# A change to a kernel

A Trainium2 kernel in raw Bass. Each change is traced through the code before it is run; then its result is given, and at the end why.

## The inputs

The reference program's inputs, by name, type and shape:

~~~text
x: float32 [8, 512, 256]
ctx_1024: float32 [8, 64, 256]
mask_BxS2_bf1: bool [8, 64]
mask_Bx1x1xS2_ff1: float32 [8, 1, 1, 64]
mask_SxS2_ik1: int32 [512, 64]
g_xattn: float32 [4]
g_ffn: float32 [4]
L0_xattn_Wq: float32 [256, 256]
L0_xattn_bq: float32 [256]
L0_xattn_Wkv: float32 [256, 512]
L0_xattn_bkv: float32 [512]
L0_xattn_Wo: float32 [256, 256]
L0_xattn_bo: float32 [256]
L0_ffn_gamma_light: float32 [256]
L0_ffn_wq_light: float32 [256, 512]
L0_ffn_wkv_light: float32 [256, 1024]
L0_ffn_wo_light: float32 [512, 256]
L0_ffn_q_routing_token: float32 [256]
L0_ffn_kv_routing_token: float32 [256]
L0_ffn_gamma_heavy: float32 [256]
L0_ffn_wq_heavy: float32 [256, 512]
L0_ffn_wkv_heavy: float32 [1024, 256]
L0_ffn_wo_heavy: float32 [512, 256]
L1_xattn_Wq: float32 [256, 256]
L1_xattn_bq: float32 [256]
L1_xattn_Wk: float32 [256, 256]
L1_xattn_bk: float32 [256]
L1_xattn_Wv: float32 [256, 256]
L1_xattn_bv: float32 [256]
L1_xattn_Wo: float32 [256, 256]
L1_xattn_bo: float32 [256]
L1_ffn_ln_gamma: float32 [256]
L1_ffn_ln_beta: float32 [256]
L1_ffn_fc1_q: int32 [256, 1024]
L1_ffn_fc1_scales: float32 [2, 1024]
L1_ffn_fc1_bias: float32 [1024]
L1_ffn_fc2_q: int32 [1024, 256]
L1_ffn_fc2_scales: float32 [8, 256]
L1_ffn_fc2_bias: float32 [256]
L2_xattn_Wq: float32 [256, 256]
L2_xattn_bq: float32 [256]
L2_xattn_Wk: float32 [256, 256]
L2_xattn_bk: float32 [256]
L2_xattn_Wv: float32 [256, 256]
L2_xattn_bv: float32 [256]
L2_ffn_wf: float32 [256, 256]
L2_ffn_uf: float32 [256, 256]
L2_ffn_bf: float32 [256]
L2_ffn_wi: float32 [256, 256]
L2_ffn_ui: float32 [256, 256]
L2_ffn_bi: float32 [256]
L2_ffn_wc: float32 [256, 256]
L2_ffn_uc: float32 [256, 256]
L2_ffn_bc: float32 [256]
L2_ffn_wo: float32 [256, 256]
L2_ffn_uo: float32 [256, 256]
L2_ffn_bo: float32 [256]
L2_ffn_in_c: float32 [256]
L3_xattn_w_q: float32 [256, 256]
L3_xattn_b_q: float32 [256]
L3_xattn_w_k: float32 [256, 256]
L3_xattn_b_k: float32 [256]
L3_xattn_w_v: float32 [256, 256]
L3_xattn_b_v: float32 [256]
L3_xattn_w_o: float32 [256, 256]
L3_xattn_b_o: float32 [256]
L3_ffn_gate_w: float32 [8, 256]
L3_ffn_rms_w: float32 [256]
L3_ffn_W1: float32 [8, 704, 256]
L3_ffn_W2: float32 [8, 704, 256]
L3_ffn_W3: float32 [8, 256, 704]
~~~

## The kernel

This version passes the check below. Parts that the changes do not touch are left out, as marked.

~~~python
from contextlib import ExitStack
from math import exp
import concourse.bass as bass
from concourse import mybir
import numpy as np
F32 = mybir.dt.float32
BF16 = mybir.dt.bfloat16
I32 = mybir.dt.int32
U8 = mybir.dt.uint8
ALU = mybir.AluOpType
ACT = mybir.ActivationFunctionType
AX_X = mybir.AxisListType.X
P = 128
B, S, D = 8, 512, 256
TB = S // P
NT = B * TB
KD = D // P
SC = 64
# ... lines 19 to 21 left out
G = 4
GR = P // G
# ... lines 24 to 26 left out
NE, DE = 8, 704
KE = -(-DE // P)
HE = DE // 2
# ... lines 30 to 32 left out
def shape_constants():
# ... lines 34 to 36 left out
    row = p % GR
# ... lines 38 to 65 left out
def constant_columns():
    at, cols = 0, {}
# ... lines 68 to 73 left out
CONST_AT, CONST_N = constant_columns()
# ... lines 75 to 85 left out
        self.tensor, self.at, self.end = tensor, first, end
# ... lines 87 to 103 left out
    def mark(self, ins):
        ins.then_inc(self.sem, 1)
        self.k += 1
# ... lines 107 to 111 left out
    def settle(self, back=0):
# ... lines 113 to 116 left out
def flamingo_kernel(nc, T, out, stages):
    ctx = ExitStack()
    with ctx:
# ... lines 120 to 141 left out
        x_all = sb("x_all", [P, NT + TB, D])
        consts = sb("consts", [P, CONST_N])
        ctx2T = sb("ctx2T", [P, KD, B, 2 * SC])
# ... lines 145 to 148 left out
        xn = sb("xn", [P, TB, D])
        xnT = sb("xnT", [P, KD, S])
        stats = sb("stats", [P, TB, 6])
        mean_var = sb("mean_var", [P, TB, 2])
        var_eps = sb("var_eps", [P, TB])
        rstd = sb("rstd", [P, TB])
        moe_small = sb("moe_small", [P, MOE_N])
        PS = ctx.enter_context(nc.psum_tensor("PS", [P, 8, 512], F32))
        def const(name, rows=P):
            at, n = CONST_AT[name]
# ... lines 159 to 167 left out
        x_updated = sem("x_updated")
# ... lines 169 to 176 left out
        for k, name in enumerate(stages):
            s = Names()
            s.name, s.k = name, k
            s.previous = plans[-1] if plans else None
# ... lines 181 to 184 left out
            s.a = Carver(mem, 2 * W_N, 2 * W_N + A_N)
            s.mem = mem
# ... lines 187 to 193 stand in the diff
            s.gate_out = tg[:, 7:8]
            s.gate = tg[:, STAGES.index(name) // 2 + 4 * (STAGES.index(name) % 2):][:, 0:1]
# ... lines 196 to 204 left out
        def dve_layernorm(dve, order, s, i, last_read=None):
# ... lines 206 to 208 left out
            dve.sem_inc(spare, 1)
# ... lines 210 to 212 left out
            dve.tensor_scalar(var_eps[:], mean_var[:, :, 1], LN_EPS, None, ALU.add).then_inc(s.var_ready, 1)
# ... lines 214 to 222 left out
        def ln_variance(dve, order, s):
            order.settle()
            dve.sem_inc(spare, 1)
# ... lines 226 to 228 left out
            dve.tensor_scalar(var_eps[:], mean_var[:, :, 1], LN_EPS, None, ALU.add).then_inc(s.var_ready, 1)
# ... lines 230 to 236 left out
        def stage_start(eng, s):
            if not s.handed:
                eng.wait_ge(x_updated, s.x_before)
            if s.k >= 2:
                eng.wait_ge(sems_cleared, s.k - 1)
                eng.sem_inc(spare, 1)
# ... lines 243 to 246 left out
        def pool_rstd(pool, s, i):
            pool.wait_ge(s.var_ready, i + 1)
            nc.gpsimd.tensor_tensor(rstd[:], var_eps[:], minus_half[:], ALU.pow).then_inc(s.rstd_ready, 1)
# ... lines 250 to 261 left out
        env = Names()
        env.LN_MARKS, env.PS, env.act_copy_xnT, env.const = LN_MARKS, PS, act_copy_xnT, const
        env.ctx2T, env.dve_layernorm, env.ident, env.mean_var = ctx2T, dve_layernorm, ident, mean_var
        env.minus_half, env.nc, env.ones_bf = minus_half, nc, ones_bf
        env.pe_transpose_xn, env.pool_rstd, env.rstd, env.spare = pe_transpose_xn, pool_rstd, rstd, spare
        env.stage_start, env.stats, env.var_eps, env.x_all = stage_start, stats, var_eps, x_all
        env.x_updated, env.xn, env.xnT, env.zeros_ready = x_updated, xn, xnT, zeros_ready
        env.x_loaded = x_loaded
        env.pool_order, env.ln_stats, env.ln_variance, env.ln_apply = pool_order, ln_stats, ln_variance, ln_apply
        def load_x(sp, b):
            sp.dma_start(x_all[:, b * TB:(b + 1) * TB, :], T["x"][b].rearrange("(t p) d -> p t d", p=P)).then_inc(x_loaded[min(b, 2)], 16)
        def clear_sems(sp, k):
# ... lines 274 to 279 stand in the diff
                if k > 0:
                    sp.wait_ge(x_updated, NT * k)
                if k >= 2 and not s.handed:
                    clear_sems(sp, k)
# ... lines 284 to 291 left out
                for later in plans[k + 1:k + 2]:
                    for dst, src in later.first_loads:
                        sp.dma_start(dst, src).then_inc(later.keys_loaded, 16)
                    for dst, src in later.loads:
                        sp.dma_start(dst, src).then_inc(later.weights_loaded, 16)
                    if later.early_sync_program:
                        later.early_sync_program(sp, env, later)
# ... lines 299 to 305 stand in the diff
        @block.gpsimd
        def _(pool):
# ... lines 308 to 315 left out
        def _(act):
# ... lines 317 to 319 left out
            act.dma_start(xn[:], ctx_v).then_inc(ctx_loaded, 16)
# ... lines 321 to 324 left out
            for k in range(KD):
                act.wait_ge(ctx_psum, k + 1)
                src = PS[:, k, :].rearrange("p (b s) -> p b s", s=SC)
                for e in range(2):
                    nc.scalar.activation(ctx2T[:, k, :, e * SC:(e + 1) * SC], src, ACT.Copy).then_inc(ctx_ready, 1)
# ... lines 330 to 333 left out
        def _(dve):
# ... lines 335 to 338 left out
            dve.sem_inc(zeros_ready, 1)
# ... lines 340 to 357 left out
def plan_xattn(s, T, sem, small):
    L = s.name[:2]
    s.rope, s.masked = L == "L0", L in ("L0", "L1")
    take = s.w.take
    s.wq, s.wk, s.wv, s.wo = take(KD, D), take(KD, D), take(KD, D), take(KD, D)
    s.bq, s.bk, s.bv, s.bo = take(KD), take(KD), take(D), take(D)
# ... lines 364 to 384 left out
    s.kT = take(KD, B * SC)
    s.vbd = take(B, D)
    s.max, s.maxT = take(S), take(S)
    take = s.a.take
    s.kbd = take(B, KD, P)
    s.qT = take(3, KD, S)
    s.gbo = take(D)
    s.mean_var, s.var_eps, s.rstd = take(NT, 2), take(NT), take(NT)
# ... lines 393 to 398 stand in the diff
        s.mask_row = take(B * SC // 2).bitcast(BF16)
# ... lines 400 to 407 stand in the diff
        "den_psum", "recip_ready", "o_ready", "y_psum", "biased")}
    s.front = plan_routing(s, T, sem, small) if L == "L3" else None
    s.turns = B + 4 if s.front else B + 2
    s.units = plan_units(s, T, sem, small) if L == "L0" else None
# ... lines 412 to 416 left out
def wait_for(eng, sem, value):
    if not (isinstance(value, int) and value <= 0):
        eng.wait_ge(sem, value)
def all_turns(eng, turn, order=None, marks=0):
# ... lines 421 to 429 left out
    turn(B, 0, ahead=False, drain=True)
BANK_O, BANK_DEN, BANK_M = 4, 5, 6
def xattn_pe(pe, e, s):
    PS, nc = e.PS, e.nc
# ... lines 434 to 442 stand in the diff
            nc.tensor.matmul(PS[:, f, :], e.const("swap"), s.kT[:, f, :], start=True, stop=True)\
                .then_inc(s.sems["swap_psum"], 1)
    def token_values(p):
        wait_for(pe, s.sems["v_ready"], 2 * (p - 1))
        for i in range(2):
            for k in range(KD):
                last = nc.tensor.matmul(PS[:, BANK_O + p % 2, i * D:(i + 1) * D], e.ctx2T[:, k, 2 * p + i, :], s.wv[:, k, :],
# ... lines 450 to 467 left out
    def scores(b, f):
# ... lines 469 to 472 left out
        wait_for(pe, s.sems["exp_ready"], 2 * (b - 1) + f)
# ... lines 474 to 487 stand in the diff
        pe.wait_ge(s.sems["max_ready"], 2 * (b + 1))
        if s.front and b == 0:
            pe.wait_ge(s.sems["v_ready"], B)
        if s.front:
            wait_for(pe, s.sems["recip_ready"], KD * (b - 1) + 1)
        columns = s.max.rearrange("p (c t) -> p t c", t=TB)
        for t in range(TB):
            last = nc.tensor.transpose(PS[:, BANK_DEN if s.front else BANK_M, t * P:(t + 1) * P], columns[:, t, :], e.ident)
        last.then_inc(s.sems["maxT_psum"], 1)
    def scores_of_keys(b, f, after):
        pe.wait_ge(s.sems["maxT_ready"], b + 1)
# ... lines 499 to 505 stand in the diff
        last.then_inc(s.sems["shifted_psum"], 1)
    def values(b, f):
        if b == 0 and f == 0:
            pe.wait_ge(s.sems["v_ready"], B)
        pe.wait_ge(s.sems["exp_ready"], 2 * b + f + 1)
# ... lines 511 to 517 stand in the diff
        wait_for(pe, s.sems["recip_ready"], KD * b + f)
        if s.front:
# ... lines 520 to 525 left out
    def project_out(b, t):
# ... lines 527 to 530 left out
        if t % 2 == 1:
            last.then_inc(s.sems["y_psum"], 1)
# ... lines 533 to 535 left out
    def turn_y(b):
        pe.wait_ge(m.sems["y_ready"], TB * (b + 1))
# ... lines 538 to 558 left out
        nc.tensor.matmul(out, e.const("before"), m.picked[:, TB * NE:(2 * TB + 1) * NE], start=True, stop=False)
# ... lines 560 to 569 left out
    for n in range(s.turns):
        now, before, old, route, place = turn_of(s, n)
# ... lines 572 to 579 left out
        if n + 1 < B:
# ... lines 581 to 586 left out
            wait_for(pe, e.x_updated, s.x_before + TB * (n - 2) if n > 2 else 0)
# ... lines 588 to 605 left out
        def banks_free():
# ... lines 607 to 611 left out
            else:
                wait_for(pe, e.x_updated, s.x_before + TB * min(n - 2, B) if n > 2 else 0)
# ... lines 614 to 649 left out
    u.sum, u.minus_mean, u.ssq, u.rstd, u.n2 = (c.take(NT) for _ in range(5))
# ... lines 651 to 654 left out
    u.sems = {n: sem(f"{s.name}_unit_{n}") for n in ("summed", "mean", "squared", "scaled", "ready", "product", "dot", "dots")}
    u.stored = [sem(f"{s.name}_unit_stored{h}") for h in range(2)]
    return u
def units_sync(sp, e, s):
    u = s.units
    for b in range(EARLY_UNITS):
        if b == 3:
            sp.wait_ge(s.xnT_psum, KD * B)
            sp.wait_ge(u.stored[0], 16)
            sp.dma_start(e.xn[:], u.rows[0]).then_inc(s.next.parts[0].sems["loaded"], 16)
# ... lines 665 to 677 left out
def product(pool, e, u, b):
    pool.wait_ge(u.stored[b % 2], 16 * (b // 2 + 1))
    tiles = u.unit[:, b % 2, :, :]
    e.nc.gpsimd.tensor_tensor(tiles, tiles, u.token.rearrange("p (o d) -> p o d", o=1).broadcast_to([P, TB, D]), ALU.mult)\
        .then_inc(u.sems["product"], 1)
def dots(pool, e, u, b):
    c = slice(b * TB, (b + 1) * TB)
    pool.wait_ge(u.sems["dot"], TB * (b + 1))
# ... lines 686 to 698 stand in the diff
        nc.scalar.activation(e.xnT[:, k, :], PS[:, BANK_M + k, :], ACT.Copy).then_inc(s.xnT_ready, 1)
    def query(b, f):
# ... lines 701 to 703 left out
            wait_for(act, s.sems["swap_psum"], KD * (b + 1))
        nc.scalar.activation(s.raw[:, f, :] if s.rope else s.qT[:, b % 3, f, :], PS[:, BANK_M + f, :], ACT.Identity,
# ... lines 706 to 712 stand in the diff
        nc.scalar.activation(s.maxT, PS[:, BANK_DEN if s.front else BANK_M, :], ACT.Copy).then_inc(s.sems["maxT_ready"], 1)
    m = s.front
# ... lines 715 to 736 left out
    def normalised(b):
# ... lines 738 to 740 left out
        for t in range(TB):
            nc.scalar.activation(m.y_rows[b % Y_BUFS][:, t, 0:D], e.x_all[:, b * TB + t, :], ACT.Identity,
                                 bias=m.shift[:, b % 2, t:t + 1], scale=m.scale[:, b % 2, t:t + 1]).then_inc(m.sems["y_ready"], 1)
    def residual(b):
# ... lines 745 to 749 left out
        act.dma_start(m.T["out"][b * S:(b + 1) * S, :].rearrange("(t p) d -> p t d", p=P),
                      e.x_all[:, b * TB:(b + 1) * TB, :]).then_inc(m.out_stored, 16)
    def apply_norm(b):
        act.wait_ge(m.sems["xn_shift"], b + 1)
        wait_for(act, s.xnT_psum, KD * b)
        for t in range(TB):
            nc.scalar.activation(e.xn[:, t, :], e.x_all[:, b * TB + t, :], ACT.Identity,
                                 bias=m.xn_shift[:, b * TB + t:b * TB + t + 1], scale=s.rstd[:, b * TB + t:b * TB + t + 1]).then_inc(s.ln_ready, 1)
    u = s.units
    def unit_sums(b):
        act.wait_ge(e.x_updated, s.x_before + TB * (b + 1))
# ... lines 761 to 786 left out
    for n in range(s.turns):
        now, before, old, route, place = turn_of(s, n)
# ... lines 789 to 791 left out
        if handed and n == 1:
            act.wait_ge(e.x_updated, s.x_before)
# ... lines 794 to 820 left out
        if route:
            ratios(n - 3)
            copy_ranks(n - 3)
# ... lines 824 to 837 stand in the diff
        order.settle()
        c = slice(b * TB, (b + 1) * TB)
        dve.tensor_scalar(s.var_eps[:, c], s.mean_var[:, c, 1], LN_EPS, None, ALU.add).then_inc(s.var_ready, 1)
    def apply(b):
        dve.wait_ge(s.rstd_ready, b + 1)
# ... lines 843 to 849 stand in the diff
        tail_add(dve, e, handed, 0)
    stats(0)
    if handed:
        tail_sum(dve, e, handed, 1)
    dve.wait_ge(s.keys_loaded, 16 * len(s.first_loads))
    if s.masked:
# ... lines 856 to 865 left out
    dve.wait_ge(s.sems["k_ready"], KD)
# ... lines 867 to 886 left out
    dve.sem_inc(s.sems["keys"], 1)
# ... lines 888 to 913 left out
    def normalise(b, f):
# ... lines 915 to 918 left out
        dve.tensor_tensor(s.o[:, b % 2, f, :], PS[:, BANK_O, :], s.recip, ALU.mult).then_inc(s.sems["o_ready"], 1)
    def add_out(b):
# ... lines 921 to 927 stand in the diff
    if m:
# ... lines 929 to 984 left out
    def norm_stats(b):
        dve.wait_ge(e.x_updated, s.x_before + TB * (b + 1))
# ... lines 987 to 1017 left out
    for n in range(s.turns):
        now, before, old, route, place = turn_of(s, n)
        last = route and n >= B + 2
# ... lines 1021 to 1038 left out
        for b in s.stats_in_turn.get(n, ()):
            stats(b)
# ... lines 1041 to 1043 left out
            place_values(2)
            place_values(3)
# ... lines 1046 to 1051 stand in the diff
            normalise(n - 1, 0)
        if n + 2 < B and not m:
# ... lines 1054 to 1058 left out
def xattn_pool(pool, order, e, s):
    nc = e.nc
    m = s.front
    def xn_scales(b):
        c = slice(b * TB, (b + 1) * TB)
        pool.wait_ge(s.var_ready, b + 1)
        nc.gpsimd.tensor_tensor(s.rstd[:, c], s.var_eps[:, c], e.minus_half[:], ALU.pow).then_inc(s.rstd_ready, 1)
        if m:
            pool.wait_ge(s.rstd_ready, b + 1)
# ... lines 1068 to 1074 stand in the diff
    nc.gpsimd.memset(s.vbd, 0.0).then_inc(s.sems["zeroed"], 1)
    if handed:
        tail_sum_on_pool(pool, e, handed, 2)
        xn_scales(0)
        tail_sum_on_pool(pool, e, handed, 3)
        tail_sum_on_pool(pool, e, handed, 4)
    xn_scales(1)
# ... lines 1082 to 1091 stand in the diff
        order.mark(ins)
        order.settle()
    def norm_powers(b):
        pool.wait_ge(m.sems["norm_var"], b + 1)
        wait_for(pool, m.sems["residual"], TB * (b - 1))
        nc.gpsimd.tensor_tensor(m.rstd[:, b % 2, :, :].rearrange("p c t -> p (c t)"), m.var.rearrange("p c t -> p (c t)"),
                                m.minus_half, ALU.pow).then_inc(m.sems["norm_rstd"], 1)
    def row_ends(b):
        y, par = m.y_rows[b % Y_BUFS], b % 2
        pool.wait_ge(m.sems["share_ready"], b + 1)
        pool.wait_ge(m.sems["y_ready"], TB * (b + 1))
# ... lines 1103 to 1107 left out
        pool.sem_inc(m.sems["meta_ready"], 1)
# ... lines 1109 to 1176 left out
        now, before, old, route, place = turn_of(s, n)
# ... lines 1178 to 1212 left out
    s.sems = {n: sem(f"{s.name}_{n}") for n in (
        "setup", "var2_ready", "rstd2_ready", "hn_ready", "up_psum", "y_ready", "down_psum", "residual")}
    s.looks_ahead = True
    s.pe, s.act, s.dve, s.pool = ffn1_pe, ffn1_act, ffn1_dve, ffn1_pool
def ffn1_pe(pe, e, s):
    PS, nc = e.PS, e.nc
    pe.wait_ge(s.sems["setup"], 1)
    def front(i):
# ... lines 1221 to 1226 left out
                pe.wait_ge(s.sems["y_ready"], KF * i + n - 3)
# ... lines 1228 to 1235 left out
            pe.wait_ge(s.sems["y_ready"], KF * (i + 1))
# ... lines 1237 to 1240 left out
def ffn1_act(act, order, e, s):
    PS, nc = e.PS, e.nc
    act.wait_ge(s.weights_loaded, 16 * len(s.loads))
    def front(i):
# ... lines 1245 to 1254 left out
            nc.scalar.activation(s.yT[:, n, :], PS[:, 2 + n % 4, :], ACT.Silu, bias=s.b1[:, n:n + 1]).then_inc(s.sems["y_ready"], 1)
        front(i + 1)
def ffn1_dve(dve, order, e, s):
    PS = e.PS
# ... lines 1259 to 1264 left out
    def front(i):
        e.dve_layernorm(dve, order, s, i, last_read=(s.sems["residual"], 2 * i))
# ... lines 1267 to 1291 left out
def ffn1_pool(pool, order, e, s):
    nc = e.nc
    pool.wait_ge(s.sems["setup"], 1)
    def front(i):
# ... lines 1296 to 1300 left out
    bias = s.gb2.rearrange("p (o d) -> p o d", o=1).broadcast_to([P, TB, D])
    with pool.Fori(0, B) as i:
        order.turn(i, 1)
        tiles = e.x_all[:, bass.ds(i * TB, TB), :]
# ... lines 1305 to 1314 left out
    s.wq, s.wk, s.wv = take(KD, D), take(KD, D), take(KD, D)
    s.bq, s.bk, s.bv = take(KD), take(KD), take(D)
# ... lines 1317 to 1323 left out
    s.keep, s.bias = take(TB, SC), take(TB, SC)
    s.kT = take(KD, B * SC)
# ... lines 1326 to 1331 left out
    s.probsT = take(TB, P)
    s.sems = {n: sem(f"{s.name}_{n}") for n in (
        "k_psum", "k_ready", "qk_psum", "qk_ready", "v_psum", "v_ready", "setup", "scores", "shifted_ready",
        "exp_ready", "pT_psum", "pT_ready", "out_psum", "scaled")}
    s.pe, s.act, s.dve, s.pool = xattn2_pe, xattn2_act, xattn2_dve, xattn2_pool
def xattn2_pe(pe, e, s):
    PS, nc = e.PS, e.nc
# ... lines 1339 to 1344 left out
    pe.wait_ge(s.sems["k_ready"], KD + 1)
# ... lines 1346 to 1388 left out
    PS, nc = e.PS, e.nc
# ... lines 1390 to 1392 left out
        nc.scalar.activation(s.kT[:, f, :], PS[:, f, :], ACT.Identity, bias=s.bk[:, f:f + 1]).then_inc(s.sems["k_ready"], 1)
# ... lines 1394 to 1411 left out
    PS = e.PS
    dve.wait_ge(s.weights_loaded, 16 * len(s.loads))
    dve.tensor_copy(s.bq_wide, s.bq.rearrange("p (k o) -> p k o", o=1).broadcast_to([P, KD, P])).then_inc(s.sems["k_ready"], 1)
# ... lines 1415 to 1470 left out
    s.wo, s.uo = take(KD, D), take(KD, D)
# ... lines 1472 to 1483 left out
    s.a.at = s.a.end - (NT + TB) * D
    s.own = take(NT, D)
    s.last = take(TB, D)
    s.sems = {n: sem(f"{s.name}_{n}") for n in (
        "gate_psum", "gate_ready", "c_ready", "own_psum", "own_ready", "last_psum", "last_ready", "sum_ready", "pool_sum", "tanh_ready")}
# ... lines 1489 to 1491 left out
    PS, nc = e.PS, e.nc
# ... lines 1493 to 1524 left out
def ffn2_act(act, order, e, s):
    PS, nc = e.PS, e.nc
# ... lines 1527 to 1529 left out
    with act.Fori(0, B) as i:
        act.wait_ge(s.sems["c_ready"], i + 1)
        for g in range(3):
            for m in range(KD):
                act.wait_ge(s.sems["gate_psum"], NG * i + KD * g + m + 1)
                nc.scalar.activation(s.gates[:, g, m, :], PS[:, 2 + KD * g + m, :], ACT.Tanh if g == 2 else ACT.Sigmoid,
                                     bias=s.bg[:, g, m:m + 1]).then_inc(s.sems["gate_ready"], 1)
# ... lines 1537 to 1548 left out
        last = e.PS[:, 2:4, :].rearrange("p b (t d) -> p (b t) d", d=D)
# ... lines 1550 to 1561 left out
def tail_add(dve, e, f, b):
    dve.wait_ge(f.sems["tanh_ready"], b + 1)
    tiles = e.x_all[:, b * TB:(b + 1) * TB, :]
    dve.scalar_tensor_tensor(tiles, f.own[:, b * TB:(b + 1) * TB, :], f.gate, tiles, ALU.mult, ALU.add).then_inc(e.x_updated, TB)
def ffn2_dve(dve, order, e, s):
    PS = e.PS
# ... lines 1568 to 1593 left out
SLOT_ROWS = NE * RE + NE * P
# ... lines 1595 to 1597 left out
    m.T = T
# ... lines 1599 to 1603 left out
    m.stats, m.mean_var = c.take(TB, 6), c.take(TB, 2)
    m.var, m.rstd, m.minus_half, m.minus_gate = c.take(2, TB), c.take(2, 2, TB), c.take(2 * TB), c.take(1)
# ... lines 1606 to 1620 left out
    m.sems = {n: sem(f"{s.name}_{n}") for n in (
        "norm_var", "norm_rstd", "norm_ready", "y_ready", "residual", "yT_psum", "yT_ready", "lr_psum", "lr_ready",
        "xn_shift", "diff_ready", "ratio_ready", "share_ready", "picked", "ranks_psum", "ranks_ready", "slots", "meta_ready")}
# ... lines 1624 to 1636 left out
    s.T = T
    s.front = f = s.previous.front
# ... lines 1639 to 1654 left out
    s.sems = {n: sem(f"{s.name}_{n}") for n in (
        "tiles_ready", "rowT_psum", "rowT_ready", "up_psum", "gate_psum", "silu_ready", "meta_part", "meta_ready",
        "h_ready", "hT_psum", "hT_ready", "y_psum", "y_copied")}
# ... lines 1658 to 1662 left out
def moe_buffers(e, s):
# ... lines 1664 to 1667 left out
    xn = e.xn[:, :, :].rearrange("p t d -> p (t d)")
    m.row = [s.mem[:, 0:ROW_N]] + [xn[:, k * ROW_N:(k + 1) * ROW_N] for k in range(3)]
# ... lines 1670 to 1697 left out
def moe_pe(pe, e, s):
    PS, nc = e.PS, e.nc
# ... lines 1700 to 1709 left out
    def widen(j):
# ... lines 1711 to 1716 left out
        for g in range(2):
            for half in range(2):
                for k in range(KD):
                    at = (g * KD + k) * DE + half * HE
# ... lines 1721 to 1732 left out
    def narrow(j):
# ... lines 1734 to 1736 left out
        for n in range(KE):
            at = 2 * KD * DE + n * D
            last = nc.tensor.matmul(PS[:, 7, 0:D], m.hT[:, j % 2, n, :], w[:, :, at:at + D], start=n == 0, stop=n == KE - 1)
        last.then_inc(s.sems["y_psum"], 1)
# ... lines 1741 to 1753 left out
def moe_act(act, order, e, s):
    PS, nc = e.PS, e.nc
    m = moe_buffers(e, s)
    f = s.front
    def load(j):
# ... lines 1759 to 1765 left out
        row = act.value_load(s.tile_row[0:1, j:j + 1], min_val=0, max_val=SLOT_ROWS - P)
# ... lines 1767 to 1783 left out
        act.wait_ge(s.sems["y_psum"], j + 1)
# ... lines 1785 to 1801 left out
def moe_dve(dve, order, e, s):
    PS = e.PS
# ... lines 1804 to 1816 left out
    def table(a, b):
        shape = [P, b - a, NE]
        starts, tiles, tmp = e.const("slot_start")[:, a:b], m.wide[:, a:b, :], s.tile_tmp[:, a:b]
# ... lines 1820 to 1836 left out
        dve.sem_inc(s.sems["tiles_ready"], 1)
# ... lines 1838 to 1846 left out
    def copy_hidden(j):
        wait_for(dve, s.sems["y_psum"], j)
# ... lines 1849 to 1853 left out
    def weigh(j):
        row, r = m.row[j % 4], slice(j % 4, j % 4 + 1)
# ... lines 1856 to 1859 left out
        dve.tensor_copy(s.token[:, r], row[:, D:D + 1].bitcast(mybir.dt.uint32)).then_inc(s.sems["meta_ready"], 1)
        dve.wait_ge(s.sems["meta_part"], j + 1)
        dve.tensor_tensor(s.weight[:, r], s.part[:, r], row[:, D + 2:D + 3], ALU.add).then_inc(s.sems["meta_ready"], 1)
# ... lines 1863 to 1879 left out
CH, CD = 8, 64
CT = CH * CD // P
NQ = 256
QT = NQ // P
# ... lines 1884 to 1887 left out
def plan_colt(s, T, sem, small):
    s.T = T
    take = s.w.take
    s.wq, s.wk, s.wv, s.wo, s.gamma = [], [], [], [], []
# ... lines 1892 to 1903 left out
    s.kT, s.qT, s.v = take(2, S), take(2, S), take(3, TB, P)
    s.probs, s.probsT = take(2, 2, S), take(2, 2, S)
    s.oT = take(2, CT, S)
# ... lines 1907 to 1912 stand in the diff
    s.hoT = s.earlier.rearrange("p t j -> p (t j)").rearrange("p (i m n) -> p i m n", i=2, m=CT)
    s.loads.append((s.earlier, T["table_earlier"].rearrange("p (t j) -> p t j", t=TB)))
    s.row_scores = s.mem[:, W_N - NT * P:W_N]
    s.forth = s.back, s.mem[:, W_N - NT * P - TB * D:W_N - NT * P].rearrange("p (t d) -> p t d", d=D)
    s.units = u = s.previous.units
# ... lines 1918 to 1920 left out
    s.mean_var, s.per_k = c.take(TB, 2), c.take(1)
    s.shift, s.limit, s.low, s.raise_, s.log = c.take(1), c.take(2), c.take(1), c.take(1), c.take(1)
    s.score, s.rank, s.over = c.take(NT), c.take(NT), c.take(NT)
    s.to_u, s.from_u = c.take(NT).bitcast(mybir.dt.uint32), c.take(NT).bitcast(mybir.dt.uint32)
# ... lines 1925 to 1927 left out
    s.sems = {n: sem(f"{s.name}_{n}") for n in (
        "setup", "sumsq_ready", "rnorm_ready", "unit_ready", "dots_ready", "cd_psum",
        "shifted", "cd_exp", "cd_final", "cd_log", "cd_u", "score_row", "score_psum", "score_ready", "score_stored",
        "scores_spread", "slots_ready",
        "forth_loaded0", "forth_loaded1", "zero_rows", "results_stored", "light_x", "merged")}
    s.scattered_s = [s.own_sem(f"{s.name}_scattered{h}") for h in range(2)]
    s.gathered_s = s.own_sem(f"{s.name}_gathered")
    s.parts = []
    for part in ("light", "heavy"):
        heavy = part == "heavy"
# ... lines 1938 to 1941 left out
        p.heavy, p.sems = heavy, {n: sem(f"{s.name}_{part}_{n}") for n in names}
# ... lines 1943 to 1948 left out
RANK_STEP = SCORE_STEP + 1
RANKS_PER_STEP = 3
# ... lines 1951 to 1953 left out
    for heavy in (False, True):
# ... lines 1955 to 1962 left out
BANK_Y, BANK_OT, BANK_S, BANK_PT = 0, 1, 4, 6
def colt_sync(sp, e, s):
    units = s.T["unit_rows"].rearrange("(b t p) d -> b p t d", p=P, t=TB)
    light, heavy = s.parts
    e.stage_start(sp, s)
    def load_rows(p, batch):
        sp.dma_start(e.xn[:], units[batch]).then_inc(p.sems["loaded"], 16)
    for r in range(NR // (TB * P)):
        sp.dma_start(s.T["routed_out"][r * TB * P:(r + 1) * TB * P, :].rearrange("(t p) d -> p t d", p=P),
                     e.x_all[:, NT:NT + TB, :]).then_inc(s.sems["zero_rows"], 16)
    sp.dma_start(s.T["routed_out"][NR:NR + P, :], e.x_all[:, NT, :]).then_inc(s.sems["zero_rows"], 16)
# ... lines 1974 to 2005 left out
    for i in range(B):
# ... lines 2007 to 2009 left out
        if i + 1 < B:
            scattered(i + 1)
            sp.wait_ge(heavy.sems["qx_psum"], i + 1)
# ... lines 2013 to 2018 stand in the diff
    light, heavy = s.parts
# ... lines 2020 to 2056 left out
    def turn_routed(i):
        pe.wait_ge(heavy.sems["k_ready"], CT * i + 1)
# ... lines 2059 to 2064 left out
    def queries(p, j):
# ... lines 2066 to 2069 left out
        else:
            pe.wait_ge(p.sems["k_ready"], j + 1)
# ... lines 2072 to 2076 left out
    def light_scores(j):
        g = place(light, j)
        light_sems = light.sems
        pe.wait_ge(light_sems["k_ready"], j + 1)
# ... lines 2081 to 2087 left out
    def heavy_scores(u):
        j, qt = u // QT, u % QT
        g = place(heavy, j)
        pe.wait_ge(heavy.sems["k_ready"], j + 1)
# ... lines 2092 to 2107 left out
    def light_values(j):
# ... lines 2109 to 2111 left out
        wait_for(pe, light.sems["oT_ready"], j)
# ... lines 2113 to 2117 left out
    def heavy_values(u):
        j, qt = u // QT, u % QT
# ... lines 2120 to 2122 left out
        if qt == 0 and j == 0:
            pe.wait_ge(light.sems["oT_ready"], LIGHT_STEPS)
        elif qt == 0:
            pe.wait_ge(heavy.sems["oT_ready"], j)
# ... lines 2127 to 2133 left out
    def light_out(n):
        i, t = n // TB, n % TB
        pe.wait_ge(light.sems["oT_ready"], CT * (i + 1))
        wait_for(pe, s.sems["light_x"], n)
        for m in range(CT):
# ... lines 2139 to 2153 stand in the diff
        for t in range(TB):
            last = nc.tensor.transpose(PS[0:B, BANK_Y, t * P:(t + 1) * P], s.units.dots.rearrange("p (b t) -> p t b", t=TB)[:, t, :], e.ident)
# ... lines 2156 to 2160 left out
    for j in range(LIGHT_STEPS):
# ... lines 2162 to 2178 left out
        if j == SCORE_STEP:
            pe.wait_ge(s.sems["light_x"], max(j - Y_LATER, 0))
# ... lines 2181 to 2187 left out
    for u in range(HEAVY_STEPS + 3):
# ... lines 2189 to 2204 left out
        elif u <= HEAVY_STEPS:
            heavy_values(u - 1)
# ... lines 2207 to 2214 stand in the diff
    def place(p, j):
        return j + (LIGHT_STEPS if p.heavy else 0)
# ... lines 2217 to 2234 left out
    def light_exponentials(j):
        par = j % 2
        act.wait_ge(light.sems["max_ready"], j + 1)
        for h in range(2):
            for t in range(TB):
                c = slice(t * P, (t + 1) * P)
                last = nc.scalar.activation(s.probs[:, par, h, c], PS[:, BANK_S + h, c], ACT.Exp,
                                            bias=s.maxes[:, par, TB * h + t:TB * h + t + 1],
# ... lines 2243 to 2250 left out
    def copy_probs(p, u):
        par = (u + (LIGHT_STEPS if p.heavy else 0)) % 2
        act.wait_ge(p.sems["pT_psum"], 2 * u + 1)
        nc.scalar.activation(s.probsT[:, par, 0, :], PS[:, BANK_PT, :], ACT.Copy).then_inc(p.sems["pT_ready0"], 1)
    def copy_light_oT(j):
        act.wait_ge(light.sems["pv_psum"], j + 1)
        nc.scalar.activation(s.oT[:, j // CT % 2, j % CT, :], PS[:, BANK_OT, :], ACT.Copy).then_inc(light.sems["oT_ready"], 1)
    def copy_heavy_oT(j):
        act.wait_ge(heavy.sems["pv_psum"], j + 1)
        nc.scalar.activation(s.hoT[:, j // CT % 2, j % CT, :], PS[:, BANK_OT, 0:NQ], ACT.Copy).then_inc(heavy.sems["oT_ready"], 1)
    def shifted_exp(n):
        act.wait_ge(s.sems["shifted"], n)
        nc.scalar.activation(s.e[0:B, :], s.s[0:B, :], ACT.Exp, bias=s.shift[0:B, :]).then_inc(s.sems["cd_exp"], 1)
# ... lines 2264 to 2295 left out
    for u in range(HEAVY_STEPS + 3):
# ... lines 2297 to 2312 left out
        i, qt = (u - 2 * CT - 1) // (2 * CT), (u - 2 * CT - 1) % (2 * CT)
        if u > 2 * CT and qt < QT:
            act.wait_ge(heavy.sems["y_psum"], QT * i + qt + 1)
            wait_for(act, s.sems["results_stored"], 16 * i)
            nc.scalar.activation(s.hy[:, qt, :], PS[:, BANK_Y, 0:D], ACT.Copy, scale=s.gate).then_inc(heavy.sems["y_ready"], 1)
def colt_dve(dve, order, e, s):
# ... lines 2319 to 2326 left out
    def copy_keys(p, j):
        dve.wait_ge(p.sems["k_psum"], j + 1)
        dve.tensor_copy(s.kT[:, place(p, j) % 2, :], PS[:, BANK[p.heavy, "k", j], :]).then_inc(p.sems["k_ready"], 1)
# ... lines 2330 to 2337 left out
    dve.tensor_scalar(u.n2[:, c], s.mean_var[:, :, 1], LN_EPS, None, ALU.add).then_inc(s.var_ready, 1)
# ... lines 2339 to 2369 left out
    def rank_tile(t):
        row = s.row_scores[:, t // TB * S:(t // TB + 1) * S]
# ... lines 2372 to 2375 left out
    def slots(a, b):
# ... lines 2377 to 2385 left out
        dve.tensor_copy(s.from_u[:, c], s.from_f[:, c]).then_inc(s.sems["slots_ready"], 1)
# ... lines 2387 to 2394 left out
    def copy_probs(p, u):
        par = (u + (LIGHT_STEPS if p.heavy else 0)) % 2
        dve.wait_ge(p.sems["pT_psum"], 2 * u + 2)
        dve.tensor_copy(s.probsT[:, par, 1, :], PS[:, BANK_PT + 1, :]).then_inc(p.sems["pT_ready1"], 1)
# ... lines 2399 to 2408 left out
                .then_inc(heavy.sems["norm_ready"], 1)
    def add_light(n):
# ... lines 2411 to 2421 stand in the diff
        order.mark(dve.tensor_copy(s.s[0:B, :], PS[0:B, BANK_Y, :]))
        order.mark(dve.memset(s.per_k, 1.0 / ROUTE_K))
        step(dve.tensor_reduce(s.shift[0:B, :], PS[0:B, BANK_Y, :], AX_X, ALU.max, negate=True))
# ... lines 2425 to 2432 left out
    for j in range(LIGHT_STEPS):
        routing = j < LIGHT_STEPS // 2 and j % 2 == 1
        ranks = []
        if j >= RANK_STEP:
            at = (j - RANK_STEP) * RANKS_PER_STEP
# ... lines 2438 to 2482 left out
        if j == LIGHT_STEPS // 2 - 1:
            order.settle()
            dve.sem_inc(s.sems["cd_final"], 1)
# ... lines 2486 to 2489 left out
    for u in range(HEAVY_STEPS + 3):
# ... lines 2491 to 2499 left out
        if LIGHT_STEPS + u - Y_LATER < NT:
            add_light(LIGHT_STEPS + u - Y_LATER)
# ... lines 2502 to 2511 stand in the diff
    u, c = s.units, slice((B - 1) * TB, NT)
    pool.wait_ge(s.var_ready, 1)
    nc.gpsimd.tensor_tensor(u.rstd[:, c], u.n2[:, c], e.minus_half[:], ALU.pow).then_inc(s.rstd_ready, 1)
# ... lines 2515 to 2519 left out
    def scatter(n):
# ... lines 2521 to 2524 left out
        at = (B - 1 - i) * TB + t
# ... lines 2526 to 2528 left out
    for j in range(LIGHT_STEPS):
# ... lines 2530 to 2534 left out
        if j >= first:
            for n in range(TB * (j - first), min(TB * (j - first + 1), NT)):
                scatter(n)
    for n in range(TB * (LIGHT_STEPS - first), NT):
# ... lines 2539 to 2551 stand in the diff
    k, n = w.shape
    return np.ascontiguousarray(w.reshape(k // P, P, n).transpose(1, 0, 2).reshape(P, -1))
def cols(b):
    return np.ascontiguousarray(b.reshape(-1, P).T)
def lay_out(i):
# ... lines 2557 to 2559 left out
    for name, a in shape_constants().items():
# ... lines 2561 to 2563 left out
        at, n = CONST_AT[name]
# ... lines 2565 to 2567 left out
    for L in ("L0", "L1"):
        t[f"mask_of_key_{L}"] = np.tile(t[f"mask_{L}"].reshape(B, SC).T, (2, 1))
# ... lines 2570 to 2579 left out
    for part in ("light", "heavy"):
        wkv = i[f"L0_ffn_wkv_{part}"]
        if part == "light":
            wk, wv = wkv[:, :CH * CD], wkv[:, CH * CD:]
        else:
            heads = wkv.reshape(CH, 2, CD, D)
            wk, wv = heads[:, 0].reshape(CH * CD, D).T, heads[:, 1].reshape(CH * CD, D).T
# ... lines 2587 to 2630 left out
~~~

## The check

Each version is built for the chip and then run in the instruction-level simulator with its race detector on. The run must end, and the outputs must be finite and agree with the reference within bounds. A version can fail by a data race, a semaphore race, a deadlock, NaN or inf, wrong values, a read of memory that it has not written, or a refusal by the build. The simulator fills memory that was never written with NaN and refuses most reads of bytes that still belong to an earlier tile. The race detector takes semaphore waits and drains, with what follows from them, as order. Queue order serves between TensorE's matmuls and transposes, except in the row-tile case below; on another engine it does not order a compute instruction's write after an earlier compute instruction's read, whatever the distance. It also counts as data races, when nothing orders them, two engines on one PSUM bank and 32-partition quadrant, reads included; two matmuls from different row tiles of one tiling mode into one bank and quadrant; and two Pool instructions in which different Q7 cores both read or both write the same 16 partitions, the cores being counted from each operand's start partition. A wait on an engine's compute instruction covers its earlier compute instructions. Most reads of SBUF or PSUM bytes last written under another tensor's name are refused, padding included.

## Change 1, to the kernel above

~~~diff
--- before.py
+++ after.py
@@ -187,7 +187,7 @@
             s.x_before = NT * k
             s.weights_loaded = loaded[k]
             s.looks_ahead = s.stores = False
-            s.handed = None
+            s.handed = s.front = None
             s.early_sync_program = s.sync_program = None
             s.first_loads, s.loads = [], []
             s.keys_loaded = sem(f"{name}_keys_loaded") if name.endswith("xattn") and name != "L2_xattn" else None
@@ -274,6 +274,7 @@
             for lo, hi in runs(clears[k]):
                 last = sp.sem_clear(range(lo, hi))
             last.then_inc(sems_cleared, 1)
+        env.clear_sems = clear_sems
         @block.sync
         def _(sp):
             for k, s in enumerate(plans):
@@ -299,7 +300,7 @@
                 if s.sync_program:
                     s.sync_program(sp, env, s)
                 for later in plans[k + 1:k + 2]:
-                    if later.handed:
+                    if later.front:
                         for entered in (s.xnT_psum, s.xnT_ready, s.ln_ready, s.rstd_ready):
                             sp.wait_ge(entered, 1)
                         clear_sems(sp, k + 1)
@@ -393,6 +394,8 @@
     s.probsT = take(KD, 4, S)
     s.o = take(2, KD, S)
     s.recip = take(S)
+    if L == "L1":
+        s.a.at = s.previous.back_end
     if s.masked:
         s.keep = take(B * SC)
         s.bias_of_key = take(B)
@@ -400,8 +403,10 @@
         s.ones_row = take(P // 2).bitcast(BF16)
     if s.rope:
         s.raw, s.rot2 = take(KD, S), take(KD, S)
-    s.handed = s.previous if L == "L3" else None
-    s.stats_in_turn = {0: (2,), 1: (3, 4), 2: (5, 6, 7)} if s.handed else {0: (2, 3, 4), 1: (5, 6), 2: (7,)}
+    s.handed = s.previous if L != "L0" else None
+    s.stats_in_turn = {0: (2,), 1: (3, 4), 2: (5, 6, 7)} if L == "L3" else {0: (2, 3, 4), 1: (5, 6), 2: (7,)}
+    s.of_turn = tuple(reversed(range(B))) if L == "L1" else tuple(range(B))
+    s.k_bank = 2 if L == "L1" else 0
     s.sems = {n: sem(f"{s.name}_{n}") for n in (
         "k_psum", "k_ready", "v_psum", "v_ready", "keys", "zeroed", "setup", "q_psum", "q_ready", "swap_psum", "swap_read", "q_roped",
         "scores", "max_ready", "maxT_psum", "maxT_ready", "shifted_psum", "exp_ready", "pv_psum",
@@ -434,9 +439,12 @@
     pe.wait_ge(s.keys_loaded, 16 * len(s.first_loads))
     for f in range(KD):
         for k in range(KD):
-            last = nc.tensor.matmul(PS[:, f, :], s.wk[:, k, f * P:(f + 1) * P], e.ctx2T[:, k, :, 0:SC],
+            last = nc.tensor.matmul(PS[:, s.k_bank + f, :], s.wk[:, k, f * P:(f + 1) * P], e.ctx2T[:, k, :, 0:SC],
                                     start=k == 0, stop=k == KD - 1)
         last.then_inc(s.sems["k_psum"], 1)
+    if s.handed and not s.front:
+        for qt in range(QT):
+            heavy_out(pe, e, s.handed, B - 1, qt)
     if s.rope:
         pe.wait_ge(s.sems["k_ready"], KD)
         for f in range(KD):
@@ -474,14 +482,14 @@
         qT = s.qT[:, b % 3, f, :]
         if s.masked:
             for g in range(G):
-                row = s.mask_row[g * GR:g * GR + 1, :].rearrange("a (o b s) -> a o b s", o=1, s=SC)[:, :, b:b + 1, :]
+                row = s.mask_row[g * GR:g * GR + 1, :].rearrange("a (o b s) -> a o b s", o=1, s=SC)[:, :, s.of_turn[b]:s.of_turn[b] + 1, :]
                 nc.tensor.matmul(PS[:, g, :], s.ones_row[g * GR:g * GR + 1, :],
                                  row.rearrange("a o b s -> a (o b) s").broadcast_to([1, HH, SC]), start=True, stop=False)
         for t in range(TB):
             for g in range(G):
                 r = slice(g * GR, (g + 1) * GR)
                 out = PS[:, g, :].rearrange("p (h t k) -> p h t k", h=2, t=TB)[:, :, t, :]
-                last = nc.tensor.matmul(out, qT[r, t * P:(t + 1) * P], s.kbd[r, b, f, :].rearrange("p (h k) -> p h k", h=2),
+                last = nc.tensor.matmul(out, qT[r, t * P:(t + 1) * P], s.kbd[r, s.of_turn[b], f, :].rearrange("p (h k) -> p h k", h=2),
                                         start=not s.masked, stop=not s.masked or t == TB - 1)
         last.then_inc(s.sems["scores"], 1)
     def turn_max(b):
@@ -499,7 +507,7 @@
         pe.wait_ge(s.sems["max_ready"], after)
         for g in range(G):
             r = slice(g * GR, (g + 1) * GR)
-            nc.tensor.matmul(PS[:, g, :], s.kbd[r, b, f, :], s.qT[r, b % 3, f, :], start=True, stop=False)
+            nc.tensor.matmul(PS[:, g, :], s.kbd[r, s.of_turn[b], f, :], s.qT[r, b % 3, f, :], start=True, stop=False)
         for g in range(G):
             r = slice(g * GR, (g + 1) * GR)
             last = nc.tensor.matmul(PS[:, g, :], s.minus_max[r, f, :], s.maxT[r, :], start=False, stop=True)
@@ -511,7 +519,7 @@
         wait_for(pe, s.sems["o_ready"], KD * b + f)
         for c in range(G):
             at = (G * f + c) * GR
-            last = nc.tensor.matmul(PS[c * GR:(c + 1) * GR, BANK_O, :], s.vbd[:, b, at:at + GR], s.probsT[:, f, c, :],
+            last = nc.tensor.matmul(PS[c * GR:(c + 1) * GR, BANK_O, :], s.vbd[:, s.of_turn[b], at:at + GR], s.probsT[:, f, c, :],
                                     start=True, stop=True)
         last.then_inc(s.sems["pv_psum"], 1)
     def denominators(b, f):
@@ -686,13 +694,13 @@
     e.nc.gpsimd.tensor_tensor(u.dots[:, c], u.raw[:, c], u.norm[:, c], ALU.mult).then_inc(u.sems["dots"], 1)
 def xattn_act(act, order, e, s):
     PS, nc = e.PS, e.nc
-    handed = s.handed
+    handed = s.handed if s.front else None
     if handed:
         tail_tanh(act, e, handed, 0)
     act.wait_ge(s.keys_loaded, 16 * len(s.first_loads))
     for f in range(KD):
         act.wait_ge(s.sems["k_psum"], f + 1)
-        nc.scalar.activation(s.kT[:, f, :], PS[:, f, :], ACT.Identity, bias=s.bk[:, f:f + 1]).then_inc(s.sems["k_ready"], 1)
+        nc.scalar.activation(s.kT[:, f, :], PS[:, s.k_bank + f, :], ACT.Identity, bias=s.bk[:, f:f + 1]).then_inc(s.sems["k_ready"], 1)
     def copy_xnT(b, k):
         act.wait_ge(s.xnT_psum, KD * b + k + 1)
         wait_for(act, s.sems["q_psum"], KD * b)
@@ -706,7 +714,7 @@
                              bias=s.bq[:, f:f + 1]).then_inc(s.sems["q_ready"], 1)
     def exponentials(b, f):
         act.wait_ge(s.sems["shifted_psum"], 2 * b + f + 1)
-        bias = dict(bias=s.bias_of_key[:, b:b + 1]) if s.masked else {}
+        bias = dict(bias=s.bias_of_key[:, s.of_turn[b]:s.of_turn[b] + 1]) if s.masked else {}
         nc.scalar.activation(s.probsT[:, f, :, :], PS[:, 0:G, :], ACT.Exp, **bias).then_inc(s.sems["exp_ready"], 1)
     def copy_max(b):
         act.wait_ge(s.sems["maxT_psum"], b + 1)
@@ -824,14 +832,14 @@
             residual(n - 3)
 def xattn_dve(dve, order, e, s):
     PS = e.PS
-    handed = s.handed
+    handed = s.handed if s.front else None
     def stats(b):
         if s.k == 0:
             dve.wait_ge(e.x_loaded[min(b, 2)], 16 * (B - 2) if b >= 2 else 16)
         if handed:
             dve.wait_ge(e.x_updated, s.x_before - NT + TB * (b + 1))
         for t in range(TB):
-            order.mark(dve.bn_stats(e.stats[:, t, :], e.x_all[:, b * TB + t, :]))
+            order.mark(dve.bn_stats(e.stats[:, t, :], e.x_all[:, s.of_turn[b] * TB + t, :]))
         order.settle()
         for t in range(TB):
             order.mark(dve.bn_aggr(s.mean_var[:, b * TB + t, :], e.stats[:, t, :]))
@@ -843,7 +851,7 @@
         wait_for(dve, s.xnT_psum, KD * b)
         for t in range(TB):
             n = b * TB + t
-            dve.tensor_scalar(e.xn[:, t, :], e.x_all[:, n, :], s.mean_var[:, n, 0:1], s.rstd[:, n:n + 1],
+            dve.tensor_scalar(e.xn[:, t, :], e.x_all[:, s.of_turn[b] * TB + t, :], s.mean_var[:, n, 0:1], s.rstd[:, n:n + 1],
                               ALU.subtract, ALU.mult).then_inc(s.ln_ready, 1)
     if handed:
         tail_sum(dve, e, handed, 0)
@@ -921,7 +929,7 @@
         dve.wait_ge(s.sems["biased"], b + 1)
         for t in range(TB):
             dve.wait_ge(s.sems["y_psum"], 2 * b + t // 2 + 1)
-            tile = e.x_all[:, b * TB + t, :]
+            tile = e.x_all[:, s.of_turn[b] * TB + t, :]
             dve.scalar_tensor_tensor(tile, PS[:, BANK_M + 1 - t // 2, (t % 2) * D:(t % 2 + 1) * D], s.gate, tile, ALU.mult, ALU.add)\
                 .then_inc(e.x_updated, 1)
     m = s.front
@@ -1046,6 +1054,10 @@
         if handed and n == 0:
             for b in range(3, B):
                 tail_add(dve, e, handed, b)
+        if s.handed and not handed and n == 0:
+            add_back(dve, e, s.handed, B - 1)
+            dve.wait_ge(s.handed.sems["merged"], TB * B)
+            dve.sem_inc(e.x_updated, NT)
         if s.rope and n + 1 < B:
             rotate(n + 1)
         if before:
@@ -1068,7 +1080,7 @@
             order.mark(nc.gpsimd.tensor_tensor(m.xn_shift[:, c], s.mean_var[:, c, 0], s.rstd[:, c], ALU.mult))
             order.settle()
             nc.gpsimd.tensor_scalar(m.xn_shift[:, c], m.xn_shift[:, c], -1.0, None, ALU.mult).then_inc(m.sems["xn_shift"], 1)
-    handed = s.handed
+    handed = s.handed if m else None
     if not handed:
         xn_scales(0)
     nc.gpsimd.memset(s.max, 0.0).then_inc(s.sems["zeroed"], 1)
@@ -1082,10 +1094,12 @@
     if handed:
         for b in range(5, B):
             tail_sum_on_pool(pool, e, handed, b)
+    if s.handed and not handed:
+        gather_back(pool, e, s.handed, B - 1)
     pool.wait_ge(s.sems["setup"], 1)
     def add_bias(b):
         pool.wait_ge(s.ln_ready, TB * (b + 1))
-        tiles = e.x_all[:, b * TB:(b + 1) * TB, :]
+        tiles = e.x_all[:, s.of_turn[b] * TB:(s.of_turn[b] + 1) * TB, :]
         nc.gpsimd.tensor_tensor(tiles, tiles, s.gbo.rearrange("p (o d) -> p o d", o=1).broadcast_to([P, TB, D]),
                                 ALU.add).then_inc(s.sems["biased"], 1)
     def step(ins):
@@ -1907,6 +1921,7 @@
     s.hq_rows, s.hxT = take(QT, D), take(KD, NQ)
     s.hy = take(QT, D)
     s.back = take(TB, D)
+    s.back_end = s.a.at
     assert s.a.at <= s.a.end - TB * S
     s.a.at = s.a.end - TB * S
     s.earlier = s.a.take(TB, S)
@@ -2013,6 +2028,30 @@
             load_routed(i + 1)
         sp.wait_ge(heavy.sems["y_ready"], QT * (i + 1))
         sp.dma_start(out[B - 1 - i], s.hy).then_inc(s.sems["results_stored"], 16)
+        if i == B - 2:
+            e.clear_sems(sp, s.k + 1)
+def heavy_out(pe, e, s, i, qt):
+    heavy = s.parts[1]
+    if i == 0 and qt == 0:
+        pe.wait_ge(s.sems["light_x"], NT)
+    pe.wait_ge(heavy.sems["oT_ready"], CT * (i + 1))
+    wait_for(pe, heavy.sems["y_ready"], QT * i + qt)
+    for m in range(CT):
+        last = e.nc.tensor.matmul(e.PS[:, BANK_Y, 0:D], s.hoT[:, i % 2, m, qt * P:(qt + 1) * P], s.wo[1][:, m, :],
+                                  start=m == 0, stop=m == CT - 1)
+    last.then_inc(heavy.sems["y_psum"], 1)
+def add_back(dve, e, s, i):
+    dve.wait_ge(s.gathered_s, 16 * TB * (i + 1))
+    for t in range(TB):
+        tile = e.x_all[:, (B - 1 - i) * TB + t, :]
+        dve.tensor_tensor(tile, tile, s.back[:, t, :], ALU.add).then_inc(s.sems["merged"], 1)
+def gather_back(pool, e, s, i):
+    pool.wait_ge(s.sems["results_stored"], 16 * (i + 1))
+    wait_for(pool, s.sems["merged"], TB * i)
+    for t in range(TB):
+        at = (B - 1 - i) * TB + t
+        e.nc.gpsimd.indirect_dma_start(s.back[:, t, :], None, s.T["routed_out"],
+                                       bass.IndirectOffsetOnAxis(s.from_u[:, at:at + 1], 0)).then_inc(s.gathered_s, 16)
 def colt_pe(pe, e, s):
     PS, nc = e.PS, e.nc
     pe.wait_ge(s.sems["setup"], 2 * 3 * KD)
@@ -2139,15 +2178,6 @@
             last = nc.tensor.matmul(PS[:, BANK_Y, 0:D], s.oT[:, i % 2, m, t * P:(t + 1) * P], s.wo[0][:, m, :],
                                     start=m == 0, stop=m == CT - 1)
         last.then_inc(light.sems["y_psum"], 1)
-    def heavy_out(i, qt):
-        if i == 0 and qt == 0:
-            pe.wait_ge(s.sems["light_x"], NT)
-        pe.wait_ge(heavy.sems["oT_ready"], CT * (i + 1))
-        wait_for(pe, heavy.sems["y_ready"], QT * i + qt)
-        for m in range(CT):
-            last = nc.tensor.matmul(PS[:, BANK_Y, 0:D], s.hoT[:, i % 2, m, qt * P:(qt + 1) * P], s.wo[1][:, m, :],
-                                    start=m == 0, stop=m == CT - 1)
-        last.then_inc(heavy.sems["y_psum"], 1)
     def turn_dots():
         pe.wait_ge(s.units.sems["dots"], EARLY_UNITS)
         pe.wait_ge(s.sems["dots_ready"], 1)
@@ -2207,8 +2237,8 @@
         if LIGHT_STEPS + u - Y_LATER < NT:
             light_out(LIGHT_STEPS + u - Y_LATER)
         i, qt = (u - 2 * CT - 1) // (2 * CT), (u - 2 * CT - 1) % (2 * CT)
-        if u > 2 * CT and qt < QT:
-            heavy_out(i, qt)
+        if u > 2 * CT and qt < QT and i < B - 1:
+            heavy_out(pe, e, s, i, qt)
 def colt_act(act, order, e, s):
     PS, nc = e.PS, e.nc
     light, heavy = s.parts
@@ -2411,11 +2441,6 @@
         dve.wait_ge(light.sems["y_psum"], n + 1)
         tile = e.x_all[:, n, :]
         dve.scalar_tensor_tensor(tile, PS[:, BANK_Y, 0:D], s.gate, tile, ALU.mult, ALU.add).then_inc(s.sems["light_x"], 1)
-    def add_back(i):
-        dve.wait_ge(s.gathered_s, 16 * TB * (i + 1))
-        for t in range(TB):
-            tile = e.x_all[:, (B - 1 - i) * TB + t, :]
-            dve.tensor_tensor(tile, tile, s.back[:, t, :], ALU.add).then_inc(s.sems["merged"], 1)
     def spread_dots():
         dve.wait_ge(s.sems["cd_psum"], 1)
         dve.wait_ge(u.stored[0], 16 * B // 2)
@@ -2502,10 +2527,7 @@
         if u % (2 * CT) == 2 * CT - 1 and u > 2 * CT:
             if u // (2 * CT) == 1:
                 dve.wait_ge(s.sems["light_x"], NT)
-            add_back(u // (2 * CT) - 1)
-    add_back(B - 1)
-    dve.wait_ge(s.sems["merged"], TB * B)
-    dve.sem_inc(e.x_updated, NT)
+            add_back(dve, e, s, u // (2 * CT) - 1)
 def colt_pool(pool, order, e, s):
     nc = e.nc
     light, heavy = s.parts
@@ -2539,13 +2561,8 @@
         scatter(n)
     for h in range(2):
         pool.wait_ge(s.scattered_s[h], 16 * NT // 2)
-    for i in range(B):
-        pool.wait_ge(s.sems["results_stored"], 16 * (i + 1))
-        wait_for(pool, s.sems["merged"], TB * i)
-        for t in range(TB):
-            at = (B - 1 - i) * TB + t
-            nc.gpsimd.indirect_dma_start(s.back[:, t, :], None, s.T["routed_out"],
-                                         bass.IndirectOffsetOnAxis(s.from_u[:, at:at + 1], 0)).then_inc(s.gathered_s, 16)
+    for i in range(B - 1):
+        gather_back(pool, e, s, i)
 PLAN = {"L0_xattn": plan_xattn, "L1_xattn": plan_xattn, "L3_xattn": plan_xattn, "L1_ffn": plan_ffn1,
         "L2_xattn": plan_xattn2, "L2_ffn": plan_ffn2, "L3_ffn": plan_moe, "L0_ffn": plan_colt}
 def rows(w):
~~~

### Trace

1. The diff, in its order.
 - Plan defaults: `s.handed = s.front = None`.
 - `env.clear_sems` is exported.
 - The sync block's look-ahead clear tests `later.front` in place of `later.handed`.
 - `plan_xattn`: L1 restarts its A carver at `s.previous.back_end` for `keep`, the masks and the ones row. `handed` becomes the previous stage for L1 as well as L3. `of_turn` is reversed for L1, and `k_bank` is 2 for L1.
 - PE: keys go to banks 2 and 3, then two `heavy_out` calls for batch index 7. Scores, values and masks are indexed by `of_turn`.
 - ACT, DVE and Pool: local `handed` is limited to the front stage, with `of_turn` indexing. DVE adds `add_back(…, B - 1)` and `sem_inc(e.x_updated, NT)` at turn 0. Pool adds `gather_back(…, B - 1)`.
 - colt: `back_end` is recorded, and the sync program clears at `i == B - 2`. `heavy_out`, `add_back` and `gather_back` become global, and their last trip leaves colt.

2. Can the last heavy batch deadlock? `HEAVY_STEPS` is not printed; 8 batches, CT = 4 and QT = 2 give 64, so u runs to 66. For u = 65 and 66, `(u - 9) // 8` is 7 with qt 0 and 1, and PE skips both. ACT still runs them, waiting for `y_psum` 15 and 16. PE supplies these inside L1, after `sems_cleared >= 1` and `keys_loaded`. SP clears after `y_ready >= QT * 7 = 14`, which ACT reaches on batch 6. The `heavy_out` waits need `y_ready` 14 and 15, both of which ACT can give. SP then gets 16, stores and signals 128. Pool gathers after 128, and DVE waits for `gathered_s` 16*4*8 = 512. No cycle is visible.

3. `add_back` in colt: u = 15 gives i = 0 and u = 63 gives i = 6. Index 7 runs once, in L1, on batch 0. `x_updated` rises by NT after `merged` reaches 32. Nothing is counted twice.

4. Does L1 read x before it is merged? `of_turn` is (7, 6, …, 0). `stats(0)` reads batch 7, merged at i = 0. Turn 0's `stats(4)` reads batch 3, merged at i = 4. Pool's gather for i = 6 waits for `merged >= 24`, and DVE's `add_back` of 6 waits for that gather, so i up to 5 is covered. `stats(6)` (batch 1, i = 6) comes in turn 1 or later, after the `merged` wait of 32. `stats(7)` (batch 0) is in turn 2. The new `merged` wait in turn 0 closes this one.

5. PSUM: bank 0 holds the heavy output while keys use 2 and 3. ACT reads bank 0 in its own colt tail, before its L1 instructions. PE's first scores write banks 0 to 3 and need ACT-made queries. A wait on those covers ACT's earlier reads of `hy` and of the key banks.

6. Space in A, in floats. L1's low takes are 2048 + 3072 + 256 + 64 + 32 + 32 + 4096 + 2048 + 512 = 12160. If colt's printed takes from `kT` on are in A from some offset X, they are 1024 + 1024 + 1536 + 2048 + 2048 + 4096 + 512 + 512 = 12800 before `hy`. So `hy` and `back` are clear of L1's low part. After `back_end` L1 takes 512 + 8 + 256 + 64 = 840. The worst overlap with `earlier` is its first 840 floats. `hoT` for i = 7 is the second half, from float 1024. Half 0 was consumed before `y_ready` 14. X and the place of `v` against `mean_var` are left out, so that overlap cannot be decided.

7. Clearing for stage 2, from colt. SP reaches `clear_sems(sp, 2)` after heavy output 6, which depends on PE, ACT, DVE and Pool work well inside colt. Its increment makes `sems_cleared` 1, exactly what `s.k - 1` needs. At k = 2 the test `not s.handed` suppresses a second clear. One clear for stage 2.

8. Is the other clear site still one per stage? The old condition was `later.handed`, and the new one is `later.front`. Stages with `front` set: L3_xattn by `plan_routing`, and also L3_ffn, since the moe plan has `s.front = f = s.previous.front`. The plan default of None is overwritten there.
 - k = 5: `later` is L3_xattn; clear 6 happens once, and k = 6 skips because `handed` is set.
 - k = 6: `later` is L3_ffn, whose `front` is L3_xattn's object. SP waits for the four entry semaphores >= 1 and runs `clear_sems(sp, 7)`.
 - k = 7: `if k >= 2 and not s.handed: clear_sems(sp, k)` runs it again if L3_ffn has `handed` None, the default. No printed moe line sets it; lines 1624 to 1654 are partly left out.

9. What does the double clear do? Clears for stages 2 to 6 give `sems_cleared` 5. The early clear 7 gives 6, which is all a stage 7 engine asks for (`s.k - 1 = 6`). The first clear comes after SP's `x_updated >= 6*NT`, so L3's handed tail has finished; that clear is not the worst part. At k = 7 SP waits only for `x_updated >= 7*NT` and clears the same range again, moving to 7. Stage 7 engines also wait for 7*NT and 6, both now met without the second clear. Their increments and waits on moe semaphores such as `tiles_ready` are therefore unordered with it. In time the clear may land while the engines still run the last routing turns, so values may survive. The missing order is still a semaphore race, and a late clear could erase counts. `clear_sems` has no guard: its loop follows the definition directly.

10. Could an unseen `s.handed` in the moe plan close this? It would make the old and new conditions select the same stages. There is little motive for it: in L3_xattn `x_updated` reaches 7*NT around turn 9 of 12, so the ordinary start wait costs nothing. The suspicion remains open only through that hidden text.

11. Weighing: the handover from colt to L1 holds on the printed lines, apart from the undecidable `v` overlap. The changed test `later.front` catches L3_ffn as well and clears its semaphores twice, the second time unordered with stage 7. The forecast is a semaphore race, with a data race in A as the lesser possibility.

Verdict before the run: it fails with a semaphore race (chance of passing: 36 in 100).

### Result

The version failed with a semaphore race.

~~~text
SemaphoreRace: DVE (I-10138) increments semaphore 169:L3_ffn_tiles_ready from 0 to 1 but is not ordered after SP (I-290), which cleared it: on hardware the increment may land before that and be discarded.
~~~

## Trying a fix

Steps 8 and 9 found this: `L3_ffn_tiles_ready` belongs to stage 7, which `later.front` also selects, so SP (I-290) clears it a second time, unordered with DVE (I-10138). The look-ahead must select only a stage with both `handed` and `front`, namely L3_xattn.

~~~diff
--- before.py
+++ after.py
@@ -301,5 +301,5 @@
                     s.sync_program(sp, env, s)
                 for later in plans[k + 1:k + 2]:
-                    if later.front:
+                    if later.handed and later.front:
                         for entered in (s.xnT_psum, s.xnT_ready, s.ln_ready, s.rstd_ready):
                             sp.wait_ge(entered, 1)
~~~

L1_xattn has `handed` without `front`, L3_ffn likely has `front` without `handed`, and only L3_xattn has both. Each stage from 2 on is then cleared once, and `sems_cleared` reaches 6 only after the clear that stage 7 waits for. The patch adds no count or space. The remaining risk is a data race in A around `s.back_end` or a mistake in the handover that the first message hid. Chance of passing: 77 in 100.

The patched version passed the check.

The pass confirms that the double clear was the fault and that `handed` stays None for L3_ffn, which the forecast could only call likely; the patched version was not run on a chip. The patch cures the fault: stage 7 is cleared once, at its ordinary place, and the handover from colt to L1 is kept. That I-290 is the second clear is inferred, since the message says only "which cleared it".

## Why change 1 failed

The rule comes from the message: an increment not ordered after a clear may be discarded. A count such as `sems_cleared` orders an engine after a clear only if no other clear can supply the count in its place. On a chip a lost `tiles_ready` could leave a waiter stuck, depending on timing (not run). In the passing kernel L3_ffn was not `handed`, so the old test `if later.handed` skipped it.

The trace in hindsight. The forecast was right, by the right cause. Steps 8 and 9 decided it. Recounted: five clears for stages 2 to 6, then counts of 6 and 7 from the two clears of stage 7; colt's A total before `hy` 12800, L1's 12160 and 840; `add_back` at u = 15 to 63. Step 8 rested on left-out moe lines for `handed`, and step 10 argued from motive; the result and the repair settle that doubt. Step 5 misnamed one access: ACT reads bank 0 and writes `hy`, it does not read `hy`. Step 6 left the `v` overlap undecided; the patched version leaves that layout alone and passed, so the check found no race there.

To carry over. When a condition that selects stages is moved to another attribute, list every plan that sets that attribute, inherited ones included, and count the clears and increments per stage against each `s.k - 1` wait.
